# A change to a kernel

A Trainium2 kernel in raw Bass. Each change is traced through the code before it is run; then its result is given, and at the end why.

## The inputs

The reference program's inputs, by name, type and shape:

~~~text
x: float32 [8, 256, 1024]
itok_B_0_2: int32 [8]
condB_thresholds: float32 [8]
condB_deltas: float32 [8]
condB_zeropoints: float32 [8]
itok_B_3_7: int32 [8]
L0_cond_W: float32 [1024, 1024]
L0_cond_lora_A: float32 [5, 1024, 32]
L0_cond_lora_B_w: float32 [1024, 32]
L2_cond_weight: float32 [8, 1024, 1024]
L3_cond_A: float32 [8, 1024, 16]
L3_cond_B: float32 [8, 16, 1024]
~~~

## The kernel

This version passes the check below.

~~~python
from contextlib import ExitStack
import concourse.bass as bass
import numpy as np
from concourse import mybir
ALU = mybir.AluOpType
ACT = mybir.ActivationFunctionType
F32 = mybir.dt.float32
F32R = mybir.dt.float32r
BF16 = mybir.dt.bfloat16
I16 = mybir.dt.int16
I32 = mybir.dt.int32
P = 128
B, S, D = 8, 256, 1024
T = D // P
BW = T * S
UW = BW // 2
CW = BW // 4
QUAD = 32
R0 = 32
R3 = 16
G = 8
TOP_LEVEL = 63.0
ROUND = 12582912.0
STEEP = 2.0 ** 40
BELOW_ONE = 1.0 - 2.0 ** -24
POOL_GROUPS = (1, 3, 5, 7)
def build(nc, x, labels, adapters, thresholds, deltas, zeropoints, w0, a0, b0, w2, b3, a3, out):
    with ExitStack() as ctx:
        def sb(name, shape, dt):
            return ctx.enter_context(nc.sbuf_tensor(name, shape, dt))
        def ps(name, shape):
            return ctx.enter_context(nc.psum_tensor(name, shape, F32))
        def sem(name):
            return ctx.enter_context(nc.semaphore(name))
        w0_hi = sb("w0_hi", [P, T, T * P], F32R)
        w0_lo = sb("w0_lo", [P, T, T * P], F32R)
        w2_sb = sb("w2_sb", [P, T, T * P], F32)
        x_raw = sb("x_raw", [P, BW], F32)
        x_hi = sb("x_hi", [P, 2, BW], F32R)
        x_lo = sb("x_lo", [P, 2, BW], F32R)
        a0_raw = sb("a0_raw", [P, T, R0], F32)
        a0_split = sb("a0_split", [P, T, 4, R0], F32R)
        b0_split = sb("b0_split", [P, D], F32R)
        low_split = sb("low_split", [P, S], F32R)
        magnitude = sb("magnitude", [P, UW], F32)
        cand = sb("cand", [P, 4, UW], F32)
        mask = sb("mask", [P, 4, UW], BF16)
        x2 = sb("x2", [P, 2, BW], F32)
        x3 = sb("x3", [P, 2, BW], F32)
        b3_raw = sb("b3_raw", [P, T, R3], F32)
        b3_wide = sb("b3_wide", [P, T, 4, QUAD], F32)
        a3_raw = sb("a3_raw", [P, D], F32)
        a3_split = sb("a3_split", [P, D], F32R)
        bx_split = sb("bx_split", [P, S], F32R)
        ident = sb("ident", [P, P], F32)
        zero = sb("zero", [P, 1], F32)
        ez = sb("ez", [P, 1], F32)
        thr = sb("thr", [P, G], F32)
        delta = sb("delta", [P, G], F32)
        zp = sb("zp", [P, G], F32)
        sorted_thr = sb("sorted_thr", [P, G], F32)
        thr_bias = sb("thr_bias", [P, G], F32)
        inv_delta = sb("inv_delta", [P, G], F32)
        top = sb("top", [P, G], F32)
        lower = sb("lower", [P, G], F32)
        upper = sb("upper", [P, G], F32)
        label_ids = sb("label_ids", [1, B], I32)
        adapter_ids = sb("adapter_ids", [1, B], I32)
        l0_ps = ps("l0_ps", [P, 2, UW])
        l2_ps = ps("l2_ps", [P, 2, CW])
        l3_ps = ps("l3_ps", [P, CW])
        bx_ps = ps("bx_ps", [P, CW])
        params_loaded = sem("params_loaded")
        b0_loaded = sem("b0_loaded")
        w0_loaded = [sem(f"w0_loaded{o}") for o in range(T)]
        x_loaded = sem("x_loaded")
        a0_loaded = sem("a0_loaded")
        w2_loaded = [sem(f"w2_loaded{q}") for q in range(4)]
        b3_loaded = sem("b3_loaded")
        a3_loaded = sem("a3_loaded")
        out_stored = [sem(f"out_stored{q}") for q in range(4)]
        ident_zeroed = sem("ident_zeroed")
        ident_ready = sem("ident_ready")
        gaps_zeroed = sem("gaps_zeroed")
        param_step = sem("param_step")
        sp_waited = sem("sp_waited")
        dve_waited = sem("dve_waited")
        pool_waited = sem("pool_waited")
        diag_added = sem("diag_added")
        w0_hi_done = sem("w0_hi_done")
        w0_split_done = sem("w0_split_done")
        b0_hi_done = sem("b0_hi_done")
        b0_split_done = sem("b0_split_done")
        x_hi_done = sem("x_hi_done")
        x_split_done = sem("x_split_done")
        a0_hi_done = sem("a0_hi_done")
        a0_split_done = sem("a0_split_done")
        low_done = sem("low_done")
        low_hi_done = sem("low_hi_done")
        low_split_done = sem("low_split_done")
        l0_done = sem("l0_done")
        mag_done = sem("mag_done")
        rounded = sem("rounded")
        masked = sem("masked")
        scaled_dve = sem("scaled_dve")
        scaled_pool = sem("scaled_pool")
        clipped = sem("clipped")
        merged = sem("merged")
        zeroed = sem("zeroed")
        x2_done = sem("x2_done")
        l2_done = sem("l2_done")
        x3_done = sem("x3_done")
        b3_done = sem("b3_done")
        a3_hi_done = sem("a3_hi_done")
        a3_split_done = sem("a3_split_done")
        bx_done = sem("bx_done")
        bx_hi_done = sem("bx_hi_done")
        bx_split_done = sem("bx_split_done")
        l3_done = sem("l3_done")
        out_done = sem("out_done")
        pool_share = len(POOL_GROUPS)
        dve_share = G - pool_share
        def all_steps(engine, step):
            step(0, 0, True, False, False)
            step(1, 1, True, True, False)
            with engine.Fori(1, B // 2) as pair:
                s = pair * 2
                step(s, 0, True, True, True)
                step(s + 1, 1, True, True, True)
            step(B, 0, False, True, True)
            step(B + 1, 1, False, False, True)
        def first(s):
            return isinstance(s, int) and s == 0
        def low_rank_half(s):
            return 0 if first(s) else 1
        def l0_unit(s, half):
            if isinstance(s, int) and s == 1 and half == 1:
                return l2_ps[:, :, :].rearrange("p n w -> p (n w)")
            return l0_ps[:, half, :]
        def l2_bank(s, q):
            if isinstance(s, int) and s == 1:
                return l0_ps[:, 1, (q % 2) * CW:(q % 2 + 1) * CW]
            return l2_ps[:, q % 2, :]
        def l3_bank(s, q):
            if isinstance(s, int) and s == B + 1:
                return l0_ps[:, q // 2, (q % 2) * CW:(q % 2 + 1) * CW]
            return l3_ps[:, :]
        block = ctx.enter_context(nc.Block())
        @block.sync
        def _(sp):
            def load_x(n):
                sp.dma_start(x_raw[:, :], x[bass.ds(n, 1)].rearrange("b p w -> p (b w)")).then_inc(x_loaded, 16)
            def load_a0(n):
                label = sp.value_load(label_ids[0:1, bass.ds(n, 1)], min_val=0, max_val=a0.shape[0] - 1)
                sp.dma_start(a0_raw[:, :, :].rearrange("p k r -> p (k r)"),
                             a0[bass.ds(label, 1)].rearrange("l p w -> p (l w)")).then_inc(a0_loaded, 16)
            for q in range(4):
                sp.sem_inc(out_stored[q], 1)
            sp.dma_start(label_ids[:, :], labels.rearrange("(a n) -> a n", a=1)).then_inc(params_loaded, 16)
            sp.dma_start(adapter_ids[:, :], adapters.rearrange("(a n) -> a n", a=1)).then_inc(params_loaded, 16)
            for dst, src in ((thr, thresholds), (delta, deltas), (zp, zeropoints)):
                sp.dma_start(dst[:, :], src.rearrange("(a n) -> a n", a=1).to_broadcast([P, G]))\
                  .then_inc(params_loaded, 16)
            load_x(0)
            sp.dma_start(w2_sb[:, 0, :], w0[0]).then_inc(w0_loaded[0], 16)
            sp.wait_ge(params_loaded, 5 * 16)
            load_a0(0)
            sp.dma_start(w2_sb[:, 1, :], w0[1]).then_inc(w0_loaded[1], 16)
            for q in range(4):
                sp.dma_start(a3_raw[q * QUAD:(q + 1) * QUAD, :], b0).then_inc(b0_loaded, 16)
            for o in range(2, T):
                sp.dma_start(w2_sb[:, o, :], w0[o]).then_inc(w0_loaded[o], 16)
                if o == T // 2:
                    sp.wait_ge(x_split_done, 1)
                    load_x(1)
                    sp.wait_ge(a0_split_done, 1)
                    load_a0(1)
            def step(s, parity, stage_a, stage_b, stage_c):
                if stage_a and not first(s):
                    sp.wait_ge(x_split_done, s + 1)
                    sp.sem_inc(sp_waited, 1)
                    load_x((s + 1) % B)
                    sp.wait_ge(a0_split_done, s + 1)
                    sp.sem_inc(sp_waited, 1)
                    load_a0((s + 1) % B)
                if stage_b:
                    adapter = sp.value_load(adapter_ids[0:1, bass.ds(s - 1, 1)], min_val=0, max_val=b3.shape[0] - 1)
                    if stage_c:
                        sp.wait_ge(b3_done, s - 1)
                        sp.sem_inc(sp_waited, 1)
                        sp.wait_ge(a3_split_done, (s - 1) * 2)
                        sp.sem_inc(sp_waited, 1)
                    else:
                        sp.wait_ge(gaps_zeroed, 2)
                    sp.dma_start(b3_raw[:, :, :].rearrange("p k r -> p (k r)"),
                                 b3[bass.ds(adapter, 1)].rearrange("l p w -> p (l w)")).then_inc(b3_loaded, 16)
                    for q in range(4):
                        sp.dma_start(a3_raw[q * QUAD:q * QUAD + R3, :],
                                     a3[bass.ds(adapter, 1)].rearrange("l r w -> r (l w)")).then_inc(a3_loaded, 16)
                if stage_a:
                    adapter = sp.value_load(adapter_ids[0:1, bass.ds(s, 1)], min_val=0, max_val=b3.shape[0] - 1)
                for q in range(4):
                    if stage_a:
                        if first(s):
                            sp.wait_ge(w0_split_done, 2 * q + 2)
                        else:
                            sp.wait_ge(l2_done, (s - 1) * 4 + (q + 1))
                            sp.sem_inc(sp_waited, 1)
                        sp.dma_start(w2_sb[:, 2 * q:2 * q + 2, :],
                                     w2[bass.ds(adapter, 1), q].rearrange("l p o w -> p (l o) w"))\
                          .then_inc(w2_loaded[q], 16)
                    if stage_c:
                        sp.wait_ge(out_done, (s - 2) * 4 + (q + 1))
                        sp.sem_inc(sp_waited, 1)
                        sp.dma_start(out[bass.ds(s - 2, 1), q].rearrange("b p w -> p (b w)"),
                                     x3[:, parity, q * CW:(q + 1) * CW]).then_inc(out_stored[q], 16)
            all_steps(sp, step)
            for q in range(4):
                sp.wait_ge(out_stored[q], 16 * B + 1)
        @block.gpsimd
        def _(pool):
            pool.memset(ident[:, :], 0.0).then_inc(ident_zeroed, 1)
            pool.wait_ge(ident_zeroed, 1)
            pool.affine_select(out=ident[:, :], in_=ident[:, :], compare_op=ALU.not_equal, fill=1.0,
                               base=0, pattern=[[-1, P]], channel_multiplier=1).then_inc(ident_ready, 1)
            pool.memset(zero[:, :], 0.0).then_inc(ident_ready, 1)
            pool.memset(b3_wide[:, :, :, :], 0.0).then_inc(gaps_zeroed, 1)
            pool.wait_ge(b0_split_done, 1)
            pool.memset(a3_raw[:, :], 0.0).then_inc(gaps_zeroed, 1)
            def rescale(s, half):
                for n, k in enumerate(POOL_GROUPS):
                    c = cand[:, k % 4, :]
                    pool.wait_ge(rounded, (s * 2 + half) * G + (k + 1))
                    pool.sem_inc(pool_waited, 1)
                    pool.tensor_scalar(c, c, -ROUND, delta[:, k:k + 1], ALU.add, ALU.mult)\
                        .then_inc(scaled_pool, 1)
            def step(s, parity, stage_a, stage_b, stage_c):
                if stage_c:
                    pool.wait_ge(b3_loaded, (s - 1) * 16)
                    if not stage_b:
                        pool.wait_ge(bx_done, s - 2)
                    pool.sem_inc(pool_waited, 1)
                    pool.tensor_copy(b3_wide[:, :, :, 0:R3],
                                     b3_raw[:, :, :].unsqueeze(2).to_broadcast([P, T, 4, R3])).then_inc(b3_done, 1)
                    pool.wait_ge(a3_hi_done, s - 1)
                    pool.wait_ge(b3_done, s - 1)
                    for n, q in enumerate((1, 3)):
                        rows = slice(q * QUAD, q * QUAD + R3)
                        pool.tensor_tensor(a3_split[rows, :], a3_raw[rows, :],
                                           a3_split[rows, :].bitcast(F32), ALU.subtract)\
                            .then_inc(a3_split_done, 1)
                        pool.wait_ge(a3_split_done, (s - 2) * 2 + (n + 1))
                if stage_a:
                    rescale(s, 0)
                    rescale(s, 1)
            pool.wait_ge(params_loaded, 5 * 16)
            all_steps(pool, step)
        @block.scalar
        def _(act):
            def split_batch(s, parity):
                act.wait_ge(x_loaded, (s + 1) * 16)
                act.activation(x_hi[:, parity, :], x_raw[:, :], ACT.Copy).then_inc(x_hi_done, 1)
                act.wait_ge(a0_loaded, (s + 1) * 16)
                act.activation(a0_split[:, :, :, :], a0_raw[:, :, :].unsqueeze(2).to_broadcast([P, T, 4, R0]),
                               ACT.Copy).then_inc(a0_hi_done, 1)
            def low_rank_hi(s):
                act.wait_ge(low_done, s + 1)
                if not first(s):
                    act.wait_ge(l0_done, s * 2)
                act.activation(low_split[:, :], bx_ps[:, 0:S], ACT.Copy).then_inc(low_hi_done, 1)
            act.wait_ge(ident_ready, 2)
            act.activation(ez[:, :], zero[:, :], ACT.Abs)
            split_batch(0, 0)
            for o in range(T):
                act.wait_ge(diag_added, o + 1)
                act.activation(w0_hi[:, o, :], w2_sb[:, o, :], ACT.Copy).then_inc(w0_hi_done, 1)
                if o == 0:
                    act.wait_ge(b0_loaded, 4 * 16)
                    act.activation(b0_split[:, :], a3_raw[:, :], ACT.Copy, scale=0.5).then_inc(b0_hi_done, 1)
                if o == 1:
                    low_rank_hi(0)
            def split_bx(s):
                act.wait_ge(bx_done, s - 1)
                act.activation(bx_split[:, :], bx_ps[:, 0:S], ACT.Copy).then_inc(bx_hi_done, 1)
            def quantise(s, half, stage_c):
                unit = s * 2 + half
                src = l0_unit(s, half)
                act.wait_ge(l0_done, 4 if isinstance(s, int) and s == 1 else unit + 1)
                if not (first(s) and half == 0):
                    act.wait_ge(masked, unit * G)
                act.activation(magnitude[:, :], src, ACT.Abs).then_inc(mag_done, 1)
                def candidate(k):
                    if not (first(s) and half == 0 and k < 4):
                        act.wait_ge(merged, unit * G + (k - 3))
                    act.activation(cand[:, k % 4, :], src, ACT.Identity, bias=ROUND,
                                   scale=inv_delta[:, k:k + 1]).then_inc(rounded, 1)
                def test(j):
                    if not (first(s) and half == 0 and j < 4):
                        if j == 3:
                            act.wait_ge(x2_done, unit)
                        else:
                            act.wait_ge(merged, unit * G + (j - 2))
                    act.activation(mask[:, j % 4, :], magnitude[:, :], ACT.Relu, bias=thr_bias[:, j:j + 1],
                                   scale=-STEEP * BELOW_ONE).then_inc(masked, 1)
                candidate(0)
                candidate(1)
                act.wait_ge(mag_done, unit + 1)
                for k in range(2, G):
                    test(k - 2)
                    candidate(k)
                    if k == 2 and half == 0 and stage_c:
                        split_bx(s)
                    if k == 6 and half == low_rank_half(s):
                        low_rank_hi(s + 1)
                test(G - 2)
                test(G - 1)
            def step(s, parity, stage_a, stage_b, stage_c):
                if stage_c:
                    act.wait_ge(a3_loaded, (s - 1) * 64)
                    act.wait_ge(l2_done, (s - 1) * 4)
                    act.activation(a3_split[:, :], a3_raw[:, :], ACT.Copy).then_inc(a3_hi_done, 1)
                    if not stage_a:
                        split_bx(s)
                if first(s):
                    split_batch(1, 1)
                if stage_a:
                    quantise(s, 0, stage_c)
                    if not first(s):
                        act.wait_ge(l0_done, s * 2)
                        split_batch(s + 1, 1 - parity)
                    quantise(s, 1, stage_c)
            act.wait_ge(param_step, 7)
            all_steps(act, step)
        @block.vector
        def _(dve):
            def split_batch(s, parity):
                dve.wait_ge(x_hi_done, s + 1)
                dve.tensor_tensor(x_lo[:, parity, :], x_raw[:, :], x_hi[:, parity, :].bitcast(F32),
                                  ALU.subtract).then_inc(x_split_done, 1)
                dve.wait_ge(a0_hi_done, s + 1)
                dve.tensor_tensor(a0_split[:, :, 2, :], a0_raw[:, :, :], a0_split[:, :, 2, :].bitcast(F32),
                                  ALU.subtract).then_inc(a0_split_done, 1)
            def low_rank_lo(s):
                rows = slice(3 * QUAD, 4 * QUAD)
                dve.wait_ge(low_hi_done, s + 1)
                dve.tensor_tensor(low_split[rows, :], bx_ps[rows, 0:S], low_split[rows, :].bitcast(F32),
                                  ALU.subtract).then_inc(low_split_done, 1)
            dve.wait_ge(params_loaded, 5 * 16)
            dve.max(sorted_thr[:, :], thr[:, :]).then_inc(param_step, 1)
            dve.reciprocal(inv_delta[:, :], delta[:, :]).then_inc(param_step, 1)
            dve.tensor_scalar(top[:, :], zp[:, :], -1.0, TOP_LEVEL, ALU.mult, ALU.add).then_inc(param_step, 1)
            dve.scalar_tensor_tensor(lower[:, :], zp[:, :], -1.0, delta[:, :], ALU.mult, ALU.mult)\
                .then_inc(param_step, 1)
            dve.wait_ge(param_step, 3)
            dve.tensor_tensor(upper[:, :], top[:, :], delta[:, :], ALU.mult).then_inc(param_step, 1)
            dve.tensor_scalar(thr_bias[:, :], sorted_thr[:, :], STEEP, 1e-30, ALU.mult, ALU.add)\
                .then_inc(param_step, 1)
            dve.wait_ge(ident_ready, 2)
            dve.wait_ge(w0_loaded[0], 16)
            def add_diag(o):
                dve.wait_ge(w0_loaded[o], 16)
                d = w2_sb[:, o, o * P:(o + 1) * P]
                dve.tensor_tensor(d, d, ident[:, :], ALU.add).then_inc(diag_added, 1)
            add_diag(0)
            dve.wait_ge(param_step, 6)
            dve.tensor_copy(top[:, :], upper[:, :]).then_inc(param_step, 1)
            split_batch(0, 0)
            for o in range(T):
                if o + 1 < T:
                    add_diag(o + 1)
                dve.wait_ge(w0_hi_done, o + 1)
                dve.tensor_tensor(w0_lo[:, o, :], w2_sb[:, o, :], w0_hi[:, o, :].bitcast(F32),
                                  ALU.subtract).then_inc(w0_split_done, 1)
                if o == 0:
                    rows = slice(QUAD, 2 * QUAD)
                    dve.wait_ge(b0_hi_done, 1)
                    dve.scalar_tensor_tensor(b0_split[rows, :], a3_raw[rows, :], 0.5,
                                             b0_split[rows, :].bitcast(F32), ALU.mult, ALU.subtract)\
                        .then_inc(b0_split_done, 1)
                if o == 1:
                    low_rank_lo(0)
            def split_bx(s):
                rows = slice(2 * QUAD, 4 * QUAD)
                dve.wait_ge(bx_hi_done, s - 1)
                dve.tensor_tensor(bx_split[rows, :], bx_ps[rows, 0:S], bx_split[rows, :].bitcast(F32),
                                  ALU.subtract).then_inc(bx_split_done, 1)
            def finish_chunk(s, parity, q, stage_c):
                cols = slice(q * CW, (q + 1) * CW)
                if stage_c:
                    dve.wait_ge(out_stored[q], (s - 2) * 16 + 1)
                    dve.wait_ge(l3_done, (s - 2) * 4 + (q + 1))
                    dve.tensor_tensor(x3[:, parity, cols], l3_bank(s, q), x3[:, parity, cols], ALU.add)\
                       .then_inc(out_done, 1)
            def drain_chunk(s, parity, q, stage_b):
                cols = slice(q * CW, (q + 1) * CW)
                if stage_b:
                    dve.wait_ge(l2_done, (s - 1) * 4 + (q + 1))
                    dve.tensor_tensor(x3[:, 1 - parity, cols], l2_bank(s, q), x2[:, 1 - parity, cols],
                                      ALU.add).then_inc(x3_done, 1)
            def quantise(s, half, parity, stage_b, stage_c):
                unit = s * 2 + half
                y = x2[:, parity, half * UW:(half + 1) * UW]
                def scale(k):
                    if k not in POOL_GROUPS:
                        c = cand[:, k % 4, :]
                        dve.wait_ge(rounded, unit * G + (k + 1))
                        dve.tensor_scalar(c, c, -ROUND, delta[:, k:k + 1], ALU.add, ALU.mult)\
                            .then_inc(scaled_dve, 1)
                def clip(k):
                    c = cand[:, k % 4, :]
                    before = sum(1 for n in POOL_GROUPS if n < k)
                    if k in POOL_GROUPS:
                        dve.wait_ge(scaled_pool, unit * pool_share + (before + 1))
                    else:
                        dve.wait_ge(scaled_dve, unit * dve_share + (k - before + 1))
                    if k == 0:
                        dve.tensor_scalar(y, c, lower[:, k:k + 1], upper[:, k:k + 1], ALU.max, ALU.min)\
                            .then_inc(merged, 1)
                    else:
                        dve.tensor_scalar(c, c, lower[:, k:k + 1], upper[:, k:k + 1], ALU.max, ALU.min)\
                            .then_inc(clipped, 1)
                def merge(k):
                    dve.wait_ge(masked, unit * G + k)
                    dve.wait_ge(clipped, unit * (G - 1) + k)
                    dve.sem_inc(dve_waited, 1)
                    dve.copy_predicated(y, mask[:, (k - 1) % 4, :].bitcast(I16), cand[:, k % 4, :])\
                        .then_inc(merged, 1)
                if not (isinstance(s, int) and s < 2):
                    dve.wait_ge(x3_done, (s - 1) * 4)
                scale(0)
                scale(1)
                clip(0)
                clip(1)
                for k in range(2, G):
                    scale(k)
                    dve.wait_ge(merged, unit * G + (k - 1))
                    merge(k - 1)
                    clip(k)
                    if k == 3 and half == 0 and stage_c:
                        split_bx(s)
                    if k == 5 and half == 0:
                        finish_chunk(s, parity, 0, stage_c)
                    if k == 3 and half == 1:
                        drain_chunk(s, parity, 1, stage_b)
                        finish_chunk(s, parity, 2, stage_c)
                    if k == 5 and half == 1:
                        drain_chunk(s, parity, 2, stage_b)
                        finish_chunk(s, parity, 3, stage_c)
                    if k == 6 and half == low_rank_half(s):
                        low_rank_lo(s + 1)
                dve.wait_ge(merged, unit * G + (G - 1))
                merge(G - 1)
                if half == 0:
                    drain_chunk(s, parity, 0, stage_b)
                    finish_chunk(s, parity, 1, stage_c)
                dve.wait_ge(masked, unit * G + G)
                dve.wait_ge(merged, unit * G + G)
                dve.sem_inc(dve_waited, 1)
                dve.copy_predicated(y, mask[:, (G - 1) % 4, :].bitcast(I16), zero[:, :].to_broadcast([P, UW]))\
                    .then_inc(zeroed, 1)
                dve.wait_ge(zeroed, unit + 1)
                dve.tensor_tensor(y, l0_unit(s, half), y, ALU.add).then_inc(x2_done, 1)
                if half == 1:
                    drain_chunk(s, parity, 3, stage_b)
            def step(s, parity, stage_a, stage_b, stage_c):
                if stage_a:
                    if first(s):
                        split_batch(1, 1)
                    quantise(s, 0, parity, stage_b, stage_c)
                    if not first(s):
                        split_batch(s + 1, 1 - parity)
                    quantise(s, 1, parity, stage_b, stage_c)
                else:
                    split_bx(s)
                    for q in range(4):
                        finish_chunk(s, parity, q, stage_c)
                        drain_chunk(s, parity, q, stage_b)
            all_steps(dve, step)
        @block.tensor
        def _(pe):
            def layer0(s, parity, half, tiles):
                for i in tiles:
                    o = half * (T // 2) + i
                    dst = l0_unit(s, half)[:, i * S:(i + 1) * S]
                    if i == 0 and not first(s) and not (isinstance(s, int) and s == 1 and half == 1):
                        pe.wait_ge(x2_done, s * 2 + (half - 1))
                    if first(s):
                        pe.wait_ge(w0_split_done, o + 1)
                    start = True
                    for w, v in ((w0_hi, x_hi), (w0_lo, x_hi), (w0_hi, x_lo)):
                        for k in range(T):
                            nc.tensor.matmul(dst, w[:, o, k * P:(k + 1) * P], v[:, parity, k * S:(k + 1) * S],
                                             start=start, stop=False)
                            start = False
                    if i == 0:
                        pe.wait_ge(low_split_done, s + 1)
                        if first(s):
                            pe.wait_ge(b0_split_done, 1)
                    last = nc.tensor.matmul(dst, b0_split[:, o * P:(o + 1) * P], low_split[:, :],
                                            start=False, stop=True)
                if i == T // 2 - 1:
                    last.then_inc(l0_done, 1)
            def low_rank0(s, parity):
                pe.wait_ge(x_split_done, s + 1)
                pe.wait_ge(a0_split_done, s + 1)
                for v in (x_hi, x_lo):
                    for k in range(T):
                        last = nc.tensor.matmul(bx_ps[:, 0:S], a0_split[:, k, :, :].rearrange("p q r -> p (q r)"),
                                                v[:, parity, k * S:(k + 1) * S],
                                                start=(v is x_hi and k == 0), stop=(v is x_lo and k == T - 1))
                last.then_inc(low_done, 1)
            def low_rank3(s, parity):
                pe.wait_ge(x3_done, (s - 1) * 4)
                pe.wait_ge(b3_done, s - 1)
                if isinstance(s, int) and s == B:
                    pe.wait_ge(low_split_done, B + 1)
                for k in range(T):
                    last = nc.tensor.matmul(bx_ps[:, 0:S], b3_wide[:, k, :, :].rearrange("p q r -> p (q r)"),
                                            x3[:, parity, k * S:(k + 1) * S], start=(k == 0), stop=(k == T - 1))
                last.then_inc(bx_done, 1)
            def step(s, parity, stage_a, stage_b, stage_c):
                if isinstance(s, int) and s == 1:
                    layer0(s, parity, 1, range(4))
                if stage_a:
                    layer0(s, parity, 0, range(4))
                if stage_c:
                    low_rank3(s, parity)
                if stage_a and not (isinstance(s, int) and s == 1):
                    layer0(s, parity, 1, range(4))
                for q in range(4):
                    if q == 3 and stage_a:
                        low_rank0(s + 1, 1 - parity)
                    if stage_c:
                        if q == 0:
                            pe.wait_ge(bx_split_done, s - 1)
                            pe.wait_ge(a3_split_done, (s - 1) * 2)
                        elif stage_b:
                            pe.wait_ge(out_done, (s - 2) * 4 + q)
                        for i in range(2):
                            o = 2 * q + i
                            last = nc.tensor.matmul(l3_bank(s, q)[:, i * S:(i + 1) * S], a3_split[:, o * P:(o + 1) * P],
                                                    bx_split[:, :], start=True, stop=True)
                        last.then_inc(l3_done, 1)
                    if stage_b:
                        pe.wait_ge(w2_loaded[q], s * 16)
                        if q == 0:
                            pe.wait_ge(x2_done, s * 2)
                        if not (isinstance(s, int) and s == 1 and q < 2):
                            pe.wait_ge(x3_done, (s - 1) * 4 + (q - 1))
                        for i in range(2):
                            o = 2 * q + i
                            for k in range(T):
                                last = nc.tensor.matmul(l2_bank(s, q)[:, i * S:(i + 1) * S],
                                                        w2_sb[:, o, k * P:(k + 1) * P],
                                                        x2[:, 1 - parity, k * S:(k + 1) * S],
                                                        start=(k == 0), stop=(k == T - 1))
                        last.then_inc(l2_done, 1)
            low_rank0(0, 0)
            all_steps(pe, step)
def kernel(x, itok_B_0_2, condB_thresholds, condB_deltas, condB_zeropoints, itok_B_3_7, L0_cond_W,
           L0_cond_lora_A, L0_cond_lora_B_w, L2_cond_weight, L3_cond_A, L3_cond_B):
    import concourse.bacc as bacc
    from concourse.bass_utils import run_bass_kernel_spmd
    def tiles_of_weights(w):
        w = np.asarray(w)
        lead = w.shape[:-2]
        n = len(lead)
        w = w.reshape(*lead, T, P, T, P)
        return np.ascontiguousarray(w.transpose(*range(n), n, n + 3, n + 2, n + 1)).reshape(*lead, T, P, T * P)
    x = np.asarray(x)
    arrays = {
        "x": x.reshape(B, S, T, P).transpose(0, 3, 2, 1).reshape(B, P, BW),
        "labels": np.asarray(itok_B_0_2),
        "adapters": np.asarray(itok_B_3_7),
        "thresholds": np.asarray(condB_thresholds),
        "deltas": np.asarray(condB_deltas),
        "zeropoints": np.asarray(condB_zeropoints),
        "w0": tiles_of_weights(L0_cond_W),
        "a0": np.asarray(L0_cond_lora_A).reshape(-1, T, P, R0).transpose(0, 2, 1, 3).reshape(-1, P, T * R0),
        "b0": np.asarray(L0_cond_lora_B_w).T,
        "w2": tiles_of_weights(L2_cond_weight).reshape(-1, 4, 2, P, T * P).transpose(0, 1, 3, 2, 4),
        "b3": np.asarray(L3_cond_B).reshape(-1, R3, T, P).transpose(0, 3, 2, 1).reshape(-1, P, T * R3),
        "a3": np.asarray(L3_cond_A).transpose(0, 2, 1),
    }
    arrays = {name: np.ascontiguousarray(a) for name, a in arrays.items()}
    nc = bacc.Bacc("TRN2", target_bir_lowering=False, num_devices=1, dynamic_dma_scratch_size=1024)
    args = [nc.dram_tensor(name, a.shape, mybir.dt.from_np(a.dtype), kind="ExternalInput").ap()
            for name, a in arrays.items()]
    out = nc.dram_tensor("out", (B, 4, P, CW), F32, kind="ExternalOutput").ap()
    build(nc, *args, out)
    got = run_bass_kernel_spmd(nc, [arrays], core_ids=[0]).results[0]["out"]
    return np.ascontiguousarray(got.reshape(B, 4, P, 2, S).transpose(0, 4, 1, 3, 2)).reshape(B, S, D)
~~~

## The check

Each version is built for the chip and then run in the instruction-level simulator with its race detector on. The run must end, and the outputs must be finite and agree with the reference within bounds. A version can fail by a data race, a semaphore race, a deadlock, NaN or inf, wrong values, a read of memory that it has not written, or a refusal by the build. The simulator fills memory that was never written with NaN and refuses most reads of bytes that still belong to an earlier tile.

## Change 1, to the kernel above

~~~diff
--- before.py
+++ after.py
@@ -142,7 +142,7 @@
                 return l0_ps[:, 1, (q % 2) * CW:(q % 2 + 1) * CW]
             return l2_ps[:, q % 2, :]
         def l3_bank(s, q):
-            if isinstance(s, int) and s == B + 1:
+            if isinstance(s, int) and s >= B:
                 return l0_ps[:, q // 2, (q % 2) * CW:(q % 2 + 1) * CW]
             return l3_ps[:, :]
         block = ctx.enter_context(nc.Block())
@@ -310,14 +310,17 @@
                     candidate(k)
                     if k == 2 and half == 0 and stage_c:
                         split_bx(s)
-                    if k == 6 and half == low_rank_half(s):
+                    if k == (5 if first(s) else 6) and half == low_rank_half(s):
                         low_rank_hi(s + 1)
                 test(G - 2)
                 test(G - 1)
             def step(s, parity, stage_a, stage_b, stage_c):
                 if stage_c:
                     act.wait_ge(a3_loaded, (s - 1) * 64)
-                    act.wait_ge(l2_done, (s - 1) * 4)
+                    if not stage_b:
+                        act.wait_ge(l3_done, (s - 2) * 4)
+                    else:
+                        act.wait_ge(l2_done, (s - 1) * 4)
                     act.activation(a3_split[:, :], a3_raw[:, :], ACT.Copy).then_inc(a3_hi_done, 1)
                     if not stage_a:
                         split_bx(s)
@@ -425,6 +428,14 @@
                     dve.sem_inc(dve_waited, 1)
                     dve.copy_predicated(y, mask[:, (k - 1) % 4, :].bitcast(I16), cand[:, k % 4, :])\
                         .then_inc(merged, 1)
+                drain_at = ((0, G), (1, 3), (1, 5), (1, G)) if stage_c else ((0, 6), (0, G), (1, 2), (1, 5))
+                finish_at = ((0, 5), (0, G), (1, 3), (1, 5))
+                def chunks_after(k):
+                    for q in range(4):
+                        if drain_at[q] == (half, k):
+                            drain_chunk(s, parity, q, stage_b)
+                        if finish_at[q] == (half, k):
+                            finish_chunk(s, parity, q, stage_c)
                 if not (isinstance(s, int) and s < 2):
                     dve.wait_ge(x3_done, (s - 1) * 4)
                 scale(0)
@@ -438,21 +449,12 @@
                     clip(k)
                     if k == 3 and half == 0 and stage_c:
                         split_bx(s)
-                    if k == 5 and half == 0:
-                        finish_chunk(s, parity, 0, stage_c)
-                    if k == 3 and half == 1:
-                        drain_chunk(s, parity, 1, stage_b)
-                        finish_chunk(s, parity, 2, stage_c)
-                    if k == 5 and half == 1:
-                        drain_chunk(s, parity, 2, stage_b)
-                        finish_chunk(s, parity, 3, stage_c)
+                    chunks_after(k)
                     if k == 6 and half == low_rank_half(s):
                         low_rank_lo(s + 1)
                 dve.wait_ge(merged, unit * G + (G - 1))
                 merge(G - 1)
-                if half == 0:
-                    drain_chunk(s, parity, 0, stage_b)
-                    finish_chunk(s, parity, 1, stage_c)
+                chunks_after(G)
                 dve.wait_ge(masked, unit * G + G)
                 dve.wait_ge(merged, unit * G + G)
                 dve.sem_inc(dve_waited, 1)
@@ -460,8 +462,6 @@
                     .then_inc(zeroed, 1)
                 dve.wait_ge(zeroed, unit + 1)
                 dve.tensor_tensor(y, l0_unit(s, half), y, ALU.add).then_inc(x2_done, 1)
-                if half == 1:
-                    drain_chunk(s, parity, 3, stage_b)
             def step(s, parity, stage_a, stage_b, stage_c):
                 if stage_a:
                     if first(s):
@@ -472,8 +472,11 @@
                     quantise(s, 1, parity, stage_b, stage_c)
                 else:
                     split_bx(s)
+                    dve.wait_ge(out_stored[0], (s - 2) * 16 + 1)
+                    drain_chunk(s, parity, 0, stage_b)
                     for q in range(4):
                         finish_chunk(s, parity, q, stage_c)
+                    for q in range(1, 4):
                         drain_chunk(s, parity, q, stage_b)
             all_steps(dve, step)
         @block.tensor
@@ -510,14 +513,40 @@
                                                 start=(v is x_hi and k == 0), stop=(v is x_lo and k == T - 1))
                 last.then_inc(low_done, 1)
             def low_rank3(s, parity):
-                pe.wait_ge(x3_done, (s - 1) * 4)
                 pe.wait_ge(b3_done, s - 1)
                 if isinstance(s, int) and s == B:
                     pe.wait_ge(low_split_done, B + 1)
                 for k in range(T):
+                    if k % 2 == 0:
+                        pe.wait_ge(x3_done, (s - 2) * 4 + (k // 2 + 1))
                     last = nc.tensor.matmul(bx_ps[:, 0:S], b3_wide[:, k, :, :].rearrange("p q r -> p (q r)"),
                                             x3[:, parity, k * S:(k + 1) * S], start=(k == 0), stop=(k == T - 1))
                 last.then_inc(bx_done, 1)
+            def layer3(s, q, shared_bank):
+                if q == 0:
+                    pe.wait_ge(bx_split_done, s - 1)
+                    pe.wait_ge(a3_split_done, (s - 1) * 2)
+                if shared_bank:
+                    pe.wait_ge(out_done, (s - 2) * 4 + q)
+                for i in range(2):
+                    o = 2 * q + i
+                    last = nc.tensor.matmul(l3_bank(s, q)[:, i * S:(i + 1) * S], a3_split[:, o * P:(o + 1) * P],
+                                            bx_split[:, :], start=True, stop=True)
+                last.then_inc(l3_done, 1)
+            def layer2(s, parity, q):
+                pe.wait_ge(w2_loaded[q], s * 16)
+                if q == 0:
+                    pe.wait_ge(x2_done, s * 2)
+                if not (isinstance(s, int) and s == 1 and q < 2):
+                    pe.wait_ge(x3_done, (s - 1) * 4 + (q - 1))
+                for i in range(2):
+                    o = 2 * q + i
+                    for k in range(T):
+                        last = nc.tensor.matmul(l2_bank(s, q)[:, i * S:(i + 1) * S],
+                                                w2_sb[:, o, k * P:(k + 1) * P],
+                                                x2[:, 1 - parity, k * S:(k + 1) * S],
+                                                start=(k == 0), stop=(k == T - 1))
+                last.then_inc(l2_done, 1)
             def step(s, parity, stage_a, stage_b, stage_c):
                 if isinstance(s, int) and s == 1:
                     layer0(s, parity, 1, range(4))
@@ -527,34 +556,22 @@
                     low_rank3(s, parity)
                 if stage_a and not (isinstance(s, int) and s == 1):
                     layer0(s, parity, 1, range(4))
-                for q in range(4):
-                    if q == 3 and stage_a:
-                        low_rank0(s + 1, 1 - parity)
-                    if stage_c:
-                        if q == 0:
-                            pe.wait_ge(bx_split_done, s - 1)
-                            pe.wait_ge(a3_split_done, (s - 1) * 2)
-                        elif stage_b:
-                            pe.wait_ge(out_done, (s - 2) * 4 + q)
-                        for i in range(2):
-                            o = 2 * q + i
-                            last = nc.tensor.matmul(l3_bank(s, q)[:, i * S:(i + 1) * S], a3_split[:, o * P:(o + 1) * P],
-                                                    bx_split[:, :], start=True, stop=True)
-                        last.then_inc(l3_done, 1)
+                if stage_a:
+                    for q in range(4):
+                        if q == 3:
+                            low_rank0(s + 1, 1 - parity)
+                        if stage_c:
+                            layer3(s, q, q > 0)
+                        if stage_b:
+                            layer2(s, parity, q)
+                else:
                     if stage_b:
-                        pe.wait_ge(w2_loaded[q], s * 16)
-                        if q == 0:
-                            pe.wait_ge(x2_done, s * 2)
-                        if not (isinstance(s, int) and s == 1 and q < 2):
-                            pe.wait_ge(x3_done, (s - 1) * 4 + (q - 1))
-                        for i in range(2):
-                            o = 2 * q + i
-                            for k in range(T):
-                                last = nc.tensor.matmul(l2_bank(s, q)[:, i * S:(i + 1) * S],
-                                                        w2_sb[:, o, k * P:(k + 1) * P],
-                                                        x2[:, 1 - parity, k * S:(k + 1) * S],
-                                                        start=(k == 0), stop=(k == T - 1))
-                        last.then_inc(l2_done, 1)
+                        layer2(s, parity, 0)
+                    for q in range(4):
+                        layer3(s, q, False)
+                    if stage_b:
+                        for q in range(1, 4):
+                            layer2(s, parity, q)
             low_rank0(0, 0)
             all_steps(pe, step)
 def kernel(x, itok_B_0_2, condB_thresholds, condB_deltas, condB_zeropoints, itok_B_3_7, L0_cond_W,
~~~

### Trace

1. Hunks in order.
- `l3_bank`: step B as well as B+1 now uses the four `l0_ps` banks.
- ACT `quantise`: for s=0, `low_rank_hi(1)` moves from k=6 to k=5.
- ACT `step`: at s=B+1 the wait before `a3_split` is on `l3_done`, not `l2_done`.
- DVE `quantise`: the `drain_at`/`finish_at` tables; drain 3 moves ahead of the last zeroing, and at s=1 all drains come earlier.
- DVE tail: drain 0, finish 0..3, drain 1..3, with an added `out_stored[0]` wait.
- PE `low_rank3`: one `x3_done` wait per chunk.
- PE `layer3`/`layer2` are split out; the tail runs layer2(0), layer3(0..3), layer2(1..3).

2. Sizes: CW = 512 fp32 is one bank and UW is two, so `l0_ps` has 4 banks, `l2_ps` 2, `l3_ps` 1 and `bx_ps` 1, eight in all. At s=8 layer3 q=0..3 names `l0_ps` banks 0,1,2,3. Can unit 15 (sample 7, half 1) still be reading them? layer2(8,0) is issued first on PE and waits `x2_done >= 16`, the increment of the DVE add that ends unit 15. The ACT reads of the same banks feed `rounded` and `masked`, which that chain waited for. The banks are free.

3. At s=9 the same four banks are rewritten with `shared_bank` False, so no `out_done` wait. Who keeps layer3(9,q) behind finish(8,q)? `low_rank3(9)` waits at k=6 for `x3_done >= 7*4+4 = 32`. drain(8,q) gives 28+q+1, so 32 is drain(8,3), which the DVE issues after finish(8,0..3). The Trainium skill (PSUM page) calls the VectorE queue strict FIFO and says that engine-attached updates fire on completion; the VectorE page adds that the next op waits for the pipe to empty, though not as a visibility fence. Here the hazard is a PSUM read before a PE overwrite, and those reads must have been consumed for the later drain to finish. `bx_split_done >= 8` is a second later DVE increment. No conflict.

4. Tail loop at s=8 (parity 0), checked for a cycle. PE: low_rank3 needs `x3_done` 25..28, `b3_done >= 7`, `low_split_done >= 9`, all from step 7 or from Pool at step 8. Then layer2(8,0) needs `x3_done >= 27`. Then layer3 needs `bx_split_done >= 7` and `a3_split_done >= 14`. DVE: split_bx(8), `out_stored[0] >= 97`, drain 0 on `l2_done >= 29`, finish 0..3 on `l3_done` 25..28, drain 1 on 30. layer2(8,2) waits `x3_done >= 29`, given by drain 0; layer2(8,3) waits 30, given by drain 1, which needs only layer2(8,1) and the finishes. It runs out with no cycle.

5. drain(8,q) overwrites `x3[:,1]`, last holding sample 5, stored in SP step 7. Six stores make `out_stored[q]` 6*16+1 = 97. For q=0 the new line waits 97; for q=1..3 the finish before it waits 97. SP's seventh store on each semaphore needs `out_done` from that same finish, so no other increment can fill the count. At s=9 the wait is 113, met by the step-8 store, and drains there do nothing.

6. ACT at s=9: `l3_done >= 28`. layer3(s,q) gives (s-2)*4+q+1, so 28 is layer3(8,3), the last reader of the old `a3_split`. `a3_raw` for that step is covered by `a3_loaded >= 8*64`. `split_bx(9)` waits `bx_done >= 8`, which PE issues after layer3(8), so `bx_split` is no longer read either. At s=8 `l2_done >= 28` remains, and layer2(7,3) follows layer3(7,3) in PE order.

7. `low_rank3` chunks: k=2c and 2c+1 read columns of chunk c; the wait is (s-2)*4+c+1, exactly drain(s-1,c). For s=2 that is 1,2,3,4; for s=9 it is 29..32. The first matmul may now write `bx_ps` before drain(s-1,3). Are old `bx_ps` reads finished? With stage_a, layer0(s,0) has already waited `low_split_done >= s+1`; s=8 has its own wait; at s=9 layer3(8,0) waited for `bx_split_done >= 7`. Ordered.

8. Steady steps, e.g. s=3: finish 0 at (0,5); at (0,8) drain 0 then finish 1; at (1,3) drain 1, finish 2; at (1,5) drain 2, finish 3; at (1,8) drain 3. Each drain q still follows the `out_stored[q]` wait of finish q. Drain 3 now stands before x2_done of unit 7: does layer2(3,3) need that? It needs `x3_done >= 10`, `out_done >= 7` through layer3, and low_rank0(4), whose splits the DVE did between the halves. None depends on unit 7's end. The next sample's `x2` overwrite waits `x3_done >= 12`, so all layer2(3) reads are finished.

9. s=1: drains at (0,6), (0,8), (1,2), (1,5). layer2(1,0) and layer2(1,1) need only `w2_loaded` and `x2_done >= 2`, both from step 0; their banks `l0_ps[:,1]` were released by that `x2_done`. layer2(1,2) waits drain 0, and low_rank0(2) waits split_batch(2), done between the halves and before drain 3. layer2(1,3) waits drain 1. Every wait points backward. `x3[:,0]` has no earlier owner, so there is no store to wait for. The read of `x2[:,0]` by the drain follows layer2, which waited for its writer. layer0(2,1) rewrites `l0_ps[:,1]` only after low_rank3(2) has seen `x3_done >= 4`.

10. s=0: ACT at k=5, half 0 waits `low_done >= 2` and `l0_done >= 2`. PE reaches both with only w0 splits and split_batch(1), which precede `quantise` on ACT and DVE. The DVE consumes it at k=6, after candidate 6, which ACT issues next. `first(s)` is false for a loop value, so steady steps stay at k=6.

11. New operands: `l3_bank` slices are single fp32 banks, read as one PSUM input by `tensor_tensor` with an SBUF second input. Each layer3 matmul is `start=True, stop=True`, so clearing bits in a bank loses no partial sum.

12. Nothing found stays open. The riskiest access is layer3(9,q) writing `l0_ps` behind finish(8,q), closed by the `x3_done` wait of 32 in `low_rank3`. The forecast is a pass.

Verdict before the run: it passes the check (chance of passing: 90 in 100).

### Result

The version passed the check.

## Why change 1 passed

A near version failed with a data race:

~~~text
RaceCondition: Single-core race (core 0)
WRITE(x3) without proper synchronization with prior op READ(x3) that updates out_stored0 to 97, but this WRITE only waited on out_stored0 >= 81. The prior op is SDMA packets on HWDGE queue of SP (qSPDynamicHW) engines 0,1,2,3,4,5,6,7,8,9,10,11,12,13,14,15 (#119 on engine 0).
Prior Instruction I-450 :  SP DMACopy out=[dt.float32@out_set:R[SP_tmp_448][[512, 128], [1, 512]], R64[SP_bcreg1_lo:SP_bcreg1_hi]] in=[dt.float32@x3_set+2048:[[4096, 128], [1, 512]], R64[SP_bcreg1_lo:SP_bcreg1_hi]] queue=qSPDynamicHW mode=Copy oob_is_err=True cce_op=AluOpType.bypass single_packet=False ant_dge_precooked=True  update:S[out_stored0]+=16
[cut]
~~~

From that version to this one:

~~~diff
--- before.py
+++ after.py
@@ -473,4 +473,5 @@
                 else:
                     split_bx(s)
+                    dve.wait_ge(out_stored[0], (s - 2) * 16 + 1)
                     drain_chunk(s, parity, 0, stage_b)
                     for q in range(4):
~~~

The easiest place to break is the tail at s=8, where `drain_chunk(s, parity, 0, stage_b)` now runs ahead of `finish_chunk(s, parity, 0, stage_c)`. That drain writes `x3[:, 1, 0:512]`, which the SP store of sample 5 reads. The sixth store on `out_stored[0]` brings it to 6*16+1 = 97. In the earlier kernel the wait for 97 stood inside `finish_chunk`, and finish 0 preceded drain 0.

The near version lacks only `dve.wait_ge(out_stored[0], (s - 2) * 16 + 1)`. Its message matches: the DMA reads `x3_set+2048`, 512 elements per partition, which is parity 1, chunk 0. It updates `out_stored0` to 97, while the write had waited only for 81, the value from finish 0 at s=7. The message does not print the writing instruction; from the code it is very likely drain(8,0).

The rule comes from the message, and the Trainium skill's DMA page agrees: a DMA is known complete at its full semaphore count, not at an intermediate value. Drains 1 to 3 follow all four finishes and need no added wait. layer3(9,q) rewriting `l0_ps` is held by `x3_done >= 32` in `low_rank3`, raised by drain(8,3) after every finish(8,q).

On a chip. No chip run of this version is shown, and a pass in the simulator leaves that open.

The trace in hindsight. The forecast was right. Step 5 decided it: it recounts 97, credits the new line for q=0 and the finishes for q=1..3. Step 2 is false in "layer2(8,0) is issued first on PE": `low_rank3(8)` precedes it, though layer2(8,0) does precede every layer3(8,q). Step 10 is false in "with only w0 splits and split_batch(1)": layer0(0,0) also waits `low_split_done >= 1` and `b0_split_done >= 1`, both raised before `quantise`. Step 12 ranked layer3(9,q) riskiest, while the near run broke at drain(8,0). The result settles, for the simulator, the tail order without a cycle and the early drains at s=1.

To carry over. When a write to a buffer is moved ahead of a step that held the wait for an outgoing DMA's read of it, recount that DMA's semaphore value at the new position and check that the writing engine has already waited for it.
